# Macaron block: two top-2 expert layers around a state-space mixer

A Trainium2 kernel in raw Bass, and a series of changes to it. Each change is traced through the code, then its result is given.

The kernel sends 2048 tokens through a routed two-of-eight expert layer, a gated convolution and state-space mixer worked in chunks of 128, and a second expert layer. In each expert layer DVE's `route` computes the row lists, Pool gathers rows of `xn_dram` into the eight-slot ring `XG`, PE runs `up` and `down` over 39 slot tiles, and DVE's `relu` and `add_bias` fill the first half of each `H` tile and `YT_all`. Finished tiles go through the twelve-slot ring `YS`, Pool scatters them to `y_dram`, the sync queue loads them back as `Y`, and the two choices of each token are added to `X`. PE, ACT and DVE share eight PSUM banks, `PS[0]` to `PS[7]`. Counting semaphores with hand-computed thresholds are the only order between engines and DMAs.

## The inputs

The reference program's inputs, by name, type and shape:

~~~text
L0_attn_x: float32 [4, 512, 128]
L0_attn_in_proj_w: float32 [772, 128]
L0_attn_conv_w: float32 [512, 4]
L0_attn_conv_b: float32 [512]
L0_attn_dt_bias: float32 [4]
L0_attn_A_log: float32 [4]
L0_attn_D: float32 [4]
L0_attn_norm_w: float32 [256]
L0_attn_out_proj_w: float32 [128, 256]
L0_attn_ln_w: float32 [128]
L0_attn_ln_b: float32 [128]
L0_ffn_Wr: float32 [128, 8]
L0_ffn_br: float32 [8]
L0_ffn_W1: float32 [8, 128, 512]
L0_ffn_b1: float32 [8, 512]
L0_ffn_W2: float32 [8, 512, 128]
L0_ffn_b2: float32 [8, 128]
~~~

## The kernel

This version passes the check below. Parts that the changes do not touch are left out, as marked.

~~~python
import concourse.bass as bass
from concourse import mybir
from contextlib import ExitStack
F32 = mybir.dt.float32
F16 = mybir.dt.float16
BF16 = mybir.dt.bfloat16
I32 = mybir.dt.int32
U32 = mybir.dt.uint32
ALU = mybir.AluOpType
ACT = mybir.ActivationFunctionType
AX = mybir.AxisListType
ds = bass.ds
P = 128
BATCH, SEQ, D = 4, 512, 128
TOK = BATCH * SEQ
NT = TOK // P
NC = SEQ // P
NE, HID, KTOP = 8, 512, 2
HC = HID // P
NG = KTOP * NT
SLOT_TILES = NG + NE - 1
TRIO = 3
SLOTS = KTOP * TOK
DENSE = SLOTS // P
XG_RING, YS_RING = 8, 12
W1W = HID + HC
W2W = HC * D + 1
INNER, STATE, HEADS, HD, TAPS = 256, 128, 4, 64, 4
CONV = INNER + 2 * STATE
IC = INNER // P
VECS = NE * HC + CONV // P + IC + NE
EPS = 1e-5
LEAST_DECAY = -100.0
RSQRT_SEED = float(0x5F3759DF)
ROUND_TO_P = 1.5 * 2.0 ** 30
MID_PAIR = SLOTS // 2
ROOT_INNER = 16.0
assert ROOT_INNER ** 2 == INNER
Z0, DT0, X0 = 0, INNER, INNER + HEADS
WCOLS = 2 * INNER + 2 * STATE + HEADS
class Steps:
    def __init__(self, engine, sem):
        self.engine, self.sem, self.n = engine, sem, 0
    def done(self, instruction):
        instruction.then_inc(self.sem, 1)
        self.n += 1
    def settle(self):
        self.engine.wait_ge(self.sem, self.n)
    def link(self, instruction):
        self.done(instruction)
        self.settle()
BLOCKS = (2, 3, 0, 1, 4, 5)
def beyond(i, n):
    return not (isinstance(i, int) and i < n)
ARRIVALS = [(t,) for t in range(6)] + [(t, t + 1) for t in range(6, DENSE, 2)]
ARRIVAL_STEP = [t - 2 for t in range(6)] + [4, 5] + [(4 * p + 1) // 3 for p in range(5, DENSE // 2)]
GROUP_OF = [g for g, tiles in enumerate(ARRIVALS) for _ in tiles]
LEAVES = [(t, t + 1) for t in range(0, DENSE - 4, 2)] + [(t,) for t in range(DENSE - 4, DENSE)]
FINAL = ((0, 4), (4, 8), (8, 12), (12, 14), (14, 16))
TURN_AT = (1, 2, 5, 3, 4)
LEAVE_STEP = [tiles[-1] + NE for tiles in LEAVES]
def arrivals_at(step):
    return [g for g, at in enumerate(ARRIVAL_STEP) if at == step]
def leaves_at(step):
    return [m for m, at in enumerate(LEAVE_STEP) if at == step]
def ring_uses(u, ring):
    return len(range(u, DENSE, ring))
def row(tensor, t):
    return tensor[:, ds(t, 1), :].rearrange("p a c -> p (a c)")
def macaron_block(nc, x, in_proj_w, conv_w, conv_b, dt_bias, A_log, D_skip, norm_w, out_proj_w,
                  ln_w, ln_b, Wr, br, W1, b1, W2, b2, out):
    ctx = ExitStack()
    with ctx:
        def sb(name, shape, dt=F32):
            return ctx.enter_context(nc.sbuf_tensor(name, shape, dt))
        def sem(name):
            return ctx.enter_context(nc.semaphore(name))
        X = sb("X", [P, NT, D])
        XN = sb("XN", [P, NT, D])
        XNT = sb("XNT", [P, TOK])
# ... lines 81 to 88 left out
        WT = sb("WT", [P, WCOLS])
# ... lines 90 to 158 left out
        XG = sb("XG", [P, XG_RING, D])
# ... lines 160 to 162 left out
        H = [sb(f"H{u}", [P, HC, P]) for u in range(TRIO)]
        YT_all = sb("YT_all", [P, SLOTS + P])
        YS = sb("YS", [P, YS_RING, D])
        Y = YT_all[:, 0:SLOTS].rearrange("p (t k d) -> p t k d", k=KTOP, t=NT)
# ... lines 167 to 185 left out
        S = sb("S", [P, INNER])
# ... lines 187 to 191 left out
        O = sb("O", [P, NT, D + 1])
        res, fin = halves[:, 0, :, :], halves[:, 1, :, :]
        PS = [ctx.enter_context(nc.psum_tensor(f"PS{i}", [P, 512], F32)) for i in range(8)]
        xn_dram = nc.dram_tensor("xn_rows", [TOK, D], F32, kind="Internal").ap()
        y_dram = nc.dram_tensor("y_rows", [SLOTS, D], F32, kind="Internal").ap()
# ... lines 197 to 238 left out
        s_start = sem("s_start")
        s_gath = [sem(f"s_gath{u}") for u in range(XG_RING)]
        s_sc = [sem(f"s_sc{u}") for u in range(YS_RING)]
        s_xt = sem("s_xt")
        s_xtc = sem("s_xtc")
        s_w1 = sem("s_w1")
        s_w2 = sem("s_w2")
        s_upa = sem("s_upa")
        s_upb = sem("s_upb")
        s_ra = sem("s_ra")
        s_rb = sem("s_rb")
        s_y = sem("s_y")
        s_ytw = sem("s_ytw")
        s_yo = sem("s_yo")
        s_ysc = sem("s_ysc")
        s_yl = [sem(f"s_yl{g}") for g in range(BATCH)]
        s_gated = sem("s_gated")
        s_comb = sem("s_comb")
        s_comb_pool = sem("s_comb_pool")
        s_out = sem("s_out")
        s_sp = sem("s_sp")
        s_spe = sem("s_spe")
# ... lines 261 to 293 left out
        N_CONST = 10
        QUARTER = NG // 4
        PARTS = (1, 2, 0, 3)
        LOGIT_BANK = (2, 2, 1, 0)
        NORM_BANK = ((3, 4, 5, 6), (3, 4, 5, 3))
        TURN_BANK = (0, 5, 6, 7, 3)
        LAST_BANK = (1, 2, 4, 0, 0)
        EARLIER = NT - NC
        N_PARAMS = 13 + 2 * IC
        WR, PARAMS, WEIGHTS = 16 * 2, 16 * N_PARAMS, 16 * (1 + NE)
        def wait_xn(engine, g):
            if g in (1, 2):
                engine.wait_ge(s_xn[1], NT + g * NC)
            else:
                engine.wait_ge(s_xn[0], NC * (1 if g == 0 else 2))
        def load_outputs(engine, layer, groups):
            for u in range(YS_RING):
                engine.wait_ge(s_sc[u], 16 * ring_uses(u, YS_RING) * (layer + 1))
            rows = y_dram.rearrange("(p t k) d -> p t k d", t=NT, k=KTOP)
            for g in groups:
                tiles = slice(g * NC, (g + 1) * NC)
                engine.dma_start(Y[:, tiles, :, :].rearrange("p t k d -> p (t k d)"),
                                 rows[:, tiles, :, :].rearrange("p t k d -> p (t k d)")).then_inc(s_yl[g], 16)
        @block.sync
        def _(sp_):
            for g in range(BATCH):
                sp_.dma_start(X[:, g * NC:(g + 1) * NC, :], xf[:, g * NC:(g + 1) * NC, :]).then_inc(s_x[g], 16)
            params = [
                (vec_rows[0:NE * HC, :], b1.rearrange("e (c p) -> (e c) p", p=P)),
                (in_rows[:, 0:2, :], in_proj_w[0:INNER, :].rearrange("(c p) d -> p c d", p=P)),
                (in_rows[:, 2:6, :], in_proj_w[INNER:INNER + CONV, :].rearrange("(c p) d -> p c d", p=P)),
                (in_rows_dt[:], in_proj_w[INNER + CONV:INNER + CONV + HEADS, :]),
                (out_rows[:], out_proj_w),
                (cw[:], conv_w.rearrange("(c p) k -> p c k", p=P)),
                (vec_rows[NE * HC:NE * HC + TAPS, :], conv_b.rearrange("(c p) -> c p", p=P)),
                (vec_rows[NE * HC + TAPS:NE * HC + TAPS + IC, :], norm_w.rearrange("(c p) -> c p", p=P)),
                (vec_rows[NE * HC + TAPS + IC:VECS, :], b2),
                (dtb[:], dt_bias.partition_broadcast(P)), (alog[:], A_log.partition_broadcast(P)),
                (lnw[:], ln_w.partition_broadcast(P)), (lnb[:], ln_b.partition_broadcast(P)),
            ]
            params += [(Dch[k * HD:(k + 1) * HD, c:c + 1], D_skip[2 * c + k:2 * c + k + 1].partition_broadcast(HD))
                       for c in range(IC) for k in range(2)]
            assert len(params) == N_PARAMS
            for dst, src in params:
                sp_.dma_start(dst, src).then_inc(s_par, 16)
            for dst, src in (
                (W1S[:, :, 0:HID], W1.rearrange("e d h -> d e h")),
                *((W2S[:, e, 0:HC * D].rearrange("p (c d) -> p c d", c=HC), W2[e].rearrange("(c p) d -> p c d", p=P))
                  for e in range(NE)),
            ):
                sp_.dma_start(dst, src).then_inc(s_w, 16)
            for layer in range(2):
                load_outputs(sp_, layer, range(BATCH))
            for g in range(BATCH):
                if g < BATCH - 1:
                    sp_.wait_ge(s_comb, 2 + g + 1)
                else:
                    sp_.wait_ge(s_comb_pool, 4)
                sp_.dma_start(of[:, g * NC:(g + 1) * NC, :], X[:, g * NC:(g + 1) * NC, :]).then_inc(s_out, 16)
            sp_.wait_ge(s_out, 16 * BATCH)
        def project_bank(n, m):
            return PS[2 + m] if n == 0 and m >= TAPS else PS[m % 2]
        def projected(n, m):
            return (1, 2, 5, 6, 3, 4)[m] if n == 0 else n * 6 + m + 1
        def heads(ap):
            return ap.rearrange("p (h d) -> p h d", h=HEADS)
        def by_chunk(k, q):
            return (decay[:, k, ds(q, 1), :].rearrange("p a h -> p (a h)").unsqueeze(2)
                    .broadcast_to([P, HEADS, HD]))
        @block.gpsimd
        def _(pool):
# ... lines 365 to 389 left out
            g.iota(iota_t[:], pattern=[[P, NT]], base=0, channel_multiplier=0, **small).then_inc(s_const, 1)
            g.iota(iota_st[:], pattern=[[1, SLOT_TILES]], base=0, channel_multiplier=0, **small).then_inc(s_const, 1)
            g.iota(iota_n[:], pattern=[[-1, P]], base=0, channel_multiplier=0, **small).then_inc(s_const, 1)
            g.iota(pair[:], pattern=[[1, KTOP], [KTOP, NT]], base=-MID_PAIR,
                   channel_multiplier=NG, **small).then_inc(s_const, 1)
            g.iota(iota_a[:], pattern=[[1, DENSE], [0, NG]], base=0, channel_multiplier=0, **small).then_inc(s_iota, 1)
            def experts(layer):
                pool.wait_ge(s_xnd, 16 * BATCH * (layer + 1))
                pool.wait_ge(s_rows, layer + 1)
                for i in range(DENSE):
                    u = i % XG_RING
                    if i >= XG_RING:
                        pool.wait_ge(s_xt, layer * len(ARRIVALS) + GROUP_OF[i - XG_RING] + 1)
                    g.indirect_dma_start(out=XG[:, u, :], out_offset=None, in_=xn_dram,
                                         in_offset=bass.IndirectOffsetOnAxis(ap=rows_in[:, i:i + 1], axis=0)
                                         ).then_inc(s_gath[u], 16)
                for m, tiles in enumerate(LEAVES):
                    pool.wait_ge(s_ysc, layer * len(LEAVES) + m + 1)
                    for i in tiles:
                        u = i % YS_RING
                        g.indirect_dma_start(out=y_dram, in_=YS[:, u, :], in_offset=None,
                                             out_offset=bass.IndirectOffsetOnAxis(ap=rows_out[:, i:i + 1], axis=0)
                                             ).then_inc(s_sc[u], 16)
            def add_output(k, g_, gated):
                xb = X[:, g_ * NC:(g_ + 1) * NC, :]
                pool.wait_ge(s_gated, gated)
                return g.tensor_tensor(xb, xb, (Y1, Y2)[k][:, g_ * NC:(g_ + 1) * NC, :], ALU.add)
            def root(out, square, least, lo, hi):
                st.link(g.tensor_scalar(rv[:, lo:hi], square, least, None, ALU.add))
                return g.tensor_tensor(out[:, lo:hi], rv[:, lo:hi], minus_half[:, lo:hi], ALU.pow)
            def root0(k):
                lo, hi = k * NC, (k + 1) * NC
                pool.wait_ge(s_var0, hi)
                root(rs, mv[:, lo:hi, 1], EPS, lo, hi).then_inc(s_root0, 1)
            def join_first():
                st.link(add_output(0, 1, 1))
                add_output(1, 1, 2).then_inc(s_comb_pool, 1)
                root0(0)
                wait_xn(pool, 0)
                st.link(add_output(0, 2, 3))
                add_output(1, 2, 4).then_inc(s_comb_pool, 1)
                root0(1)
                pool.wait_ge(s_comb, 2)
                add_output(1, 3, 5).then_inc(s_comb_pool, 1)
                root0(2)
# ... lines 435 to 438 left out
            def mixer():
                def segments(q, u):
                    if beyond(q, 2):
                        pool.wait_ge(s_seg, q - 1)
                    g.tensor_tensor(seg_rhs[u][:], upto[:].unsqueeze(1).broadcast_to([P, HEADS, P]),
                                    row(la, q).unsqueeze(2).broadcast_to([P, HEADS, P]), ALU.mult).then_inc(s_segr, 1)
# ... lines 445 to 451 left out
                def squares(q, u):
                    pool.wait_ge(s_sq, q + 1)
                    g.tensor_tensor(sq[u][:, 0, :], sq[u][:, 0, :], sq[u][:, 1, :], ALU.add).then_inc(s_sqs, 1)
                pool.wait_ge(s_par, PARAMS)
                def add_bias_ahead(k):
                    for n in (2, 3):
                        wait_xn(pool, n)
                    xb = X[:, k * NC:(k + 1) * NC, :]
                    g.tensor_tensor(xb, xb, lnb[:].unsqueeze(1).broadcast_to([P, NC, D]), ALU.add).then_inc(s_lnb, 1)
                def root1(k):
                    lo, hi = FINAL[k]
                    pool.wait_ge(s_oc, hi)
                    root(rs1, O[:, lo:hi, D], INNER * EPS, lo, hi).then_inc(s_root1, 1)
                def root2(k):
                    lo, hi = FINAL[k]
                    pool.wait_ge(s_root1, k + 1)
                    pool.wait_ge(s_var2, hi)
                    root(rs2, mv2[:, lo:hi, 1], EPS, lo, hi).then_inc(s_root2, 1)
                def root3(k, ready):
                    lo, hi = FINAL[k]
                    pool.wait_ge(s_root2, k + 1)
                    pool.wait_ge(s_var3, ready)
                    root(rs, mv[:, lo:hi, 1], EPS, lo, hi).then_inc(s_root3, 1)
                def weigh(k):
                    fb = fin[:, k * NC:(k + 1) * NC, :]
                    pool.wait_ge(s_scaled, k + 1)
                    st.done(g.tensor_tensor(fb, fb, lnw[:].unsqueeze(1).broadcast_to([P, NC, D]), ALU.mult))
                def add_normed(k):
                    xb = X[:, k * NC:(k + 1) * NC, :]
                    pool.wait_ge(s_lnb, BATCH)
                    st.settle()
                    g.tensor_tensor(xb, xb, fin[:, k * NC:(k + 1) * NC, :], ALU.add).then_inc(s_added, 1)
                for k in range(BATCH):
                    add_bias_ahead(k)
                pool.wait_ge(s_la, 1)
                segments(0, 0)
                segments(1, 1)
                def batch(b, last_batch=False):
                    for c in range(NC):
                        q = b * NC + c
                        u = c % 2
                        if not (last_batch and c >= NC - 2):
                            segments(q + 2, u)
                        if beyond(q, 3):
                            squares(q - 3, 1 - u)
                        if (b, c) == (3, 0):
                            weigh(0)
                            add_normed(0)
                        mixing(q, u)
                        if 0 < c < NC - 1:
                            pool.wait_ge(s_S, b * (NC - 1) + c)
                            g.tensor_tensor(heads(S_kept[:]), heads(S[:]), by_chunk(2, q), ALU.mult).then_inc(s_kept, 1)
                        if (b, c) == (1, 3):
                            root1(0)
                        elif (b, c) == (2, 2):
                            root2(0)
                        elif (b, c) == (2, 3):
                            root1(1)
                        elif (b, c) == (3, 1):
                            root2(1)
                            root3(0, 4)
                        elif (b, c) == (3, 2):
                            weigh(1)
                            add_normed(1)
# ... lines 516 to 538 left out
        def _(pe):
# ... lines 540 to 602 left out
            def time_project(besides):
                pe.wait_ge(s_yl[0], 16)
                keep_busy(26)
                for k in range(BATCH):
                    wait_xn(pe, k)
                    turn(1, k, XN)
                    if k < 2:
                        keep_busy(2, 5)
                    if k == 0:
                        besides(0)
                    if k != 2:
                        small(1, k, PS[2], WT[:, DT0:DT0 + HEADS], HEADS)
                    if k == 0:
                        for m in (1, 4, 5):
                            besides(m)
                    elif k == 1:
                        besides(2)
                small(1, 2, PS[2], WT[:, DT0:DT0 + HEADS], HEADS).then_inc(s_small, 1)
                besides(3)
                keep_busy(16, 4)
# ... lines 623 to 633 left out
            def experts(layer):
# ... lines 635 to 647 left out
                pe.wait_ge(s_start, layer + 1)
                pe.wait_ge(s_w, WEIGHTS)
                B0, G0, L0 = layer * SLOT_TILES, layer * len(ARRIVALS), layer * len(LEAVES)
                def arrive(g):
# ... lines 652 to 659 left out
                def up(j):
                    w = j % TRIO
                    start = pe.value_load(start_i[0:1, j:j + 1], min_val=0, max_val=SLOTS)
                    pe.wait_ge(s_xtc, G0 + GROUP_OF[min(j, DENSE - 1)] + 1)
                    pe.wait_ge(s_w1, B0 + j + 1)
                    if B0 + j >= 2:
# ... lines 666 to 669 left out
                            h = 2 * half + c
                            last = mm(PS[2 + 2 * half + j % 2][:, c * P:(c + 1) * P], W1B[w][:, h * P:(h + 1) * P],
                                      XT_all[:, ds(start, P)], start=True, stop=True)
                        last.then_inc(ready, 1)
                def down(j):
                    w = j % TRIO
                    pe.wait_ge(s_w2, B0 + j + 1)
                    pe.wait_ge(s_ra, B0 + j + 1)
                    pe.wait_ge(s_rb, B0 + j + 1)
                    if B0 + j >= 2:
                        pe.wait_ge(s_ytw, B0 + j - 1)
                    for c in range(HC):
                        last = mm(PS[1 + 6 * (j % 2)][:, 0:P], W2B[w][:, c * D:(c + 1) * D], H[w][:, c, :],
                                  start=(c == 0), stop=(c == HC - 1))
                    last.then_inc(s_y, 1)
                def leave(m):
                    pe.wait_ge(s_ytw, B0 + min(LEAVES[m][-1] + NE, SLOT_TILES))
                    if L0 + m:
                        pe.wait_ge(s_ysc, L0 + m)
                    for k, i in enumerate(LEAVES[m]):
                        last = nc.tensor.transpose(PS[6][:, k * P:(k + 1) * P],
# ... lines 691 to 704 left out
            def mixer():
                def project(n, m):
                    k = BLOCKS[m]
                    if m == 0 and not beyond(n, 1):
                        pe.wait_ge(s_xnt, BATCH + 1)
                    if 2 <= m and (n or m < TAPS):
                        pe.wait_ge(s_cv, n * TAPS + (m - 1))
                    elif beyond(n, 1):
                        pe.wait_ge(s_silu, n * 6 - 1 + m)
                    w0 = X0 + k * P if k < TAPS else Z0 + (k - TAPS) * P
                    mm(project_bank(n, m)[:], WT[:, w0:w0 + P], XNT[:, ds(n * SEQ, SEQ)], start=True,
                       stop=True).then_inc(s_proj, 1)
                def segments(q, u):
                    pe.wait_ge(s_segr, q + 1)
                    if beyond(q, 1):
                        pe.wait_ge(s_es, q)
                    mm(PS[5][:], after[:], seg_rhs[u][:].rearrange("p h t -> p (h t)"), start=True,
                       stop=True).then_inc(s_seg, 1)
                def batch(b, last_batch=False):
                    first = isinstance(b, int) and b == 0
                    def s1(c):
                        q = b * NC + c
                        tile = slice(c * P, (c + 1) * P)
                        if c == 0:
                            pe.wait_ge(s_silu, 6 if first else b * 6 + TAPS)
                        if c >= 2:
                            pe.wait_ge(s_xe, b * (NC - 1) + (c - 1))
                        elif not first:
                            if c:
                                pe.wait_ge(s_xd, q - 1)
                            else:
                                pe.wait_ge(s_xe, b * (NC - 1))
                        bank = PS[2 + c % 2]
                        for i in range(IC):
                            nc.tensor.transpose(bank[:, i * P:(i + 1) * P], conv[i][:, tile], ident[:])
                        mm(bank[:, INNER:INNER + P], conv[2][:, tile], conv[3][:, tile], start=True,
                           stop=True).then_inc(s_tr, 1)
                        if c < NC - 1:
                            if not (first and c == 0):
                                pe.wait_ge(s_bt, b * (NC - 1) + c)
                            if not first and c == 0:
                                pe.wait_ge(s_oc, q - 2)
                            if not first and c == 2:
                                pe.wait_ge(s_oc, q - 3)
                            nc.tensor.transpose(PS[4][:, 2 * P:3 * P], conv[2][:, tile], ident[:]).then_inc(s_trb, 1)
                    def s2(c):
# ... lines 751 to 768 left out
                        if c < NC - 1:
# ... lines 770 to 775 left out
                            elif c == 0 and not first:
                                pe.wait_ge(s_y2, q)
                            mm(PS[7][:, INNER:2 * INNER], btok[u][:], xend[u][:], start=True, stop=True).then_inc(s_u, 1)
                    def s3(c):
                        q = b * NC + c
                        pe.wait_ge(s_yt, q + 1)
                        if not (first and c == 0):
                            pe.wait_ge(s_y2, q)
                        if c + 1 < NC - 1:
                            pe.wait_ge(s_S, b * (NC - 1) + (c + 2))
                        for i in range(IC):
                            last = nc.tensor.transpose(PS[7][:, i * P:(i + 1) * P], yt[c % 2][:, i * P:(i + 1) * P], ident[:])
                        last.then_inc(s_yT, 1)
                    s1(0)
                    if first:
                        pe.wait_ge(s_la, 1)
                        flat = la[:].rearrange("p t h -> p (t h)")
                        for k, m in enumerate((upto, after, ones)):
                            last = mm(PS[3][:, k * NT * HEADS:(k + 1) * NT * HEADS], m[:], flat, start=True, stop=True)
                        last.then_inc(s_dec, 1)
                        segments(0, 0)
                    if not last_batch:
                        project(b + 1, 0)
                    if first:
                        segments(1, 1)
                        pe.wait_ge(s_dece, 1)
                    for c in range(NC):
# ... lines 803 to 823 left out
                def project_out(q, c):
                    pe.wait_ge(s_y2, q + 1)
                    if beyond(q, 1):
                        pe.wait_ge(s_oc, q)
                    for i in range(IC):
                        mm(PS[4][:, 0:D], y2T[:, c, i, :], WoT[:, i, :], start=(i == 0), stop=(i == IC - 1))
                    pe.wait_ge(s_sqs, q + 1)
                    mm(PS[4][:, D:D + 1], sq[c % 2][:, 0, :], ones[:, 0:1], start=True, stop=True).then_inc(s_o, 1)
                time_project(lambda m: project(0, m))
                for b in range(BATCH):
                    batch(b, b == BATCH - 1)
                turn_last(1)
                project_out(NT - 2, NC - 2)
                project_out(NT - 1, NC - 1)
            pe.wait_ge(s_pool, 1)
            keep_busy(6)
# ... lines 840 to 848 left out
        def _(act):
            A = nc.scalar.activation
            st = Steps(act, s_act)
            def apply(n, tiles):
                for t in tiles:
                    A(XN[:, t, :], X[:, t, :], ACT.Identity, bias=shift[:, t:t + 1],
                      scale=rs[:, t:t + 1]).then_inc(s_xn[1], 1)
            def store(n, g):
                act.wait_ge(s_xn[1], (n // 2) * (NT + 2 * NC) + (g + 1) * NC)
                act.dma_start(xn_dram.rearrange("(p t) d -> p t d", p=P)[:, g * NC:(g + 1) * NC, :],
                              XN[:, g * NC:(g + 1) * NC, :]).then_inc(s_xnd, 16)
            def turned(n, g):
                act.wait_ge(s_lnT, BATCH * n + g + 1)
                A(XNT[:, g * SEQ:(g + 1) * SEQ], PS[NORM_BANK[n][g]][:], ACT.Copy).then_inc(s_xnt, 1)
            def first_logits():
                for g in range(BATCH):
                    turned(0, g)
                    if g == 1:
                        act.wait_ge(s_wrm, 1)
                        A(WrC[:], PS[1][:, 0:NE], ACT.Copy).then_inc(s_wrc, 1)
                act.wait_ge(s_rs, 1)
                for g in range(BATCH):
# ... lines 871 to 873 left out
                store(0, BATCH - 1)
            def time_project(besides):
                act.wait_ge(s_xnd, 16 * BATCH)
                turned(1, 0)
                besides(0)
                besides(1)
                act.wait_ge(s_rs, 2)
                apply(1, range(NC, 2 * NC))
                turned(1, 1)
                act.wait_ge(s_rs, 3)
                apply(1, range(2 * NC, 3 * NC))
                besides(2)
                turned(1, 2)
                turned(1, 3)
            def turned_last(k):
                lo, hi = FINAL[k]
                act.wait_ge(s_lnT, 2 * BATCH + TURN_AT[k])
                A(XNT[:, lo * P:hi * P], PS[TURN_BANK[k]][:, 0:(hi - lo) * P], ACT.Copy).then_inc(s_xnt, 1)
            def normed(k):
                act.wait_ge(s_nmu, k + 1)
# ... lines 894 to 991 left out
            def mixer():
                def tap(n, m):
                    k = BLOCKS[m]
                    act.wait_ge(s_proj, projected(n, m))
                    if beyond(n, 1):
                        act.wait_ge(s_silu, n * 6 - 6 + (m + 1))
                    A(acc[m][:], PS[m % 2][:], ACT.Identity, bias=cb[:, k:k + 1],
                      scale=cw[:, k, TAPS - 1:TAPS]).then_inc(s_tap, 1)
                def silu(n, m):
                    if m < TAPS:
                        act.wait_ge(s_cv, n * TAPS + (m + 1))
                        if beyond(n, 1):
                            act.wait_ge(s_yp, n * NC)
                        A(conv[BLOCKS[m]][:], acc[m][:], ACT.Silu).then_inc(s_silu, 1)
                    else:
                        act.wait_ge(s_proj, projected(n, m))
                        A(gz[:, m - TAPS, ds(n * NC, NC), :].rearrange("p c t -> p (c t)"), project_bank(n, m)[:],
                          ACT.Silu).then_inc(s_silu, 1)
# ... lines 1010 to 1017 left out
                def load_table(function):
                    A(spare[:], ones[:, 0:1], function).then_inc(s_table, 1)
                def batch(b, last_batch=False):
                    first = isinstance(b, int) and b == 0
                    def copy_b(c):
                        act.wait_ge(s_trb, b * (NC - 1) + (c + 1))
                        if c >= 2:
                            act.wait_ge(s_u, b * (NC - 1) + (c - 1))
                        elif not first:
                            act.wait_ge(s_u, b * (NC - 1))
                        A(btok[c % 2][:], PS[4][:, 2 * P:3 * P], ACT.Copy).then_inc(s_bt, 1)
                    def squares(c):
                        q = b * NC + c
                        act.wait_ge(s_y2, q + 1)
                        if not (first and c < 2):
                            act.wait_ge(s_o, q - 1)
                        A(sq[c % 2][:], y2T[:, c, :, :], ACT.Square).then_inc(s_sq, 1)
                    copy_b(0)
                    if first:
                        act.wait_ge(s_dec, 1)
                        A(decay[:].rearrange("p k t h -> p (k t h)"), PS[3][:, 0:3 * NT * HEADS],
                          ACT.Exp).then_inc(s_dece, 1)
                        decays(0, 0)
                        decays(1, 1)
                    for c in range(NC):
                        if c + 1 < NC - 1:
                            copy_b(c + 1)
                        if not last_batch:
                            tap(b + 1, c)
                            if c == 0 and not first:
                                load_table(ACT.Exp)
                        if (b, c) == (2, 2):
                            normed(0)
                        elif (b, c) == (3, 1):
                            normed(1)
                        if not (last_batch and c >= NC - 2):
                            decays(b * NC + c + 2, c % 2)
                        if c == NC - 1:
                            if not last_batch:
                                load_table(ACT.Silu)
                                for m in range(TAPS):
                                    silu(b + 1, m)
                        if c and c < NC - 1:
                            squares(c - 1)
                        if not (first and c < 2):
                            copy_out(b * NC + c - 2)
                        if (b, c) == (3, 1):
                            turned_last(0)
                    if not last_batch:
                        silu(b + 1, TAPS)
                    squares(NC - 2)
                    if not last_batch:
                        silu(b + 1, TAPS + 1)
                    squares(NC - 1)
                time_project(lambda m: tap(0, m))
                act.wait_ge(s_sp, 1)
                A(sp[1][:], sp[0][:], ACT.Exp, scale=-1.0).then_inc(s_spe, 1)
                load_table(ACT.Silu)
                tap(0, 3)
                for m in (0, 1, 2, 4, 5, 3):
                    silu(0, m)
                load_table(ACT.Exp)
                for b in range(BATCH):
                    batch(b, b == BATCH - 1)
                turned_last(1)
                copy_out(NT - 2)
# ... lines 1084 to 1100 left out
        def _(dve):
            v = nc.vector
            st = Steps(dve, s_dve)
            side = Steps(dve, s_side)
            def rsqrt(r, val, tmp, besides=None):
                k = 0
                def link(instruction):
                    nonlocal k
                    st.done(instruction)
                    if besides:
                        besides(k)
                        k += 1
                    st.settle()
# ... lines 1114 to 1139 left out
            def norm(k):
                dve.wait_ge(s_root0, k + 1)
                dve.wait_ge(s_xnd, 16 * BATCH)
                for t in range(k * NC, (k + 1) * NC):
                    v.tensor_scalar(XN[:, t, :], X[:, t, :], mv[:, t, 0:1], rs[:, t:t + 1],
                                    ALU.subtract, ALU.mult).then_inc(s_xn[0], 1)
            def input_shift(k):
                dve.wait_ge(s_root0, k + 1)
                minus_mean(k * NC, (k + 1) * NC)
# ... lines 1149 to 1170 left out
            def route(layer):
# ... lines 1172 to 1215 left out
                st.link(v.tensor_scalar(rows_out[:], PS[5][:, 0:DENSE], float(MID_PAIR), None, ALU.add))
                v.tensor_scalar(rows_in[:], rows_out[:], 1, None, ALU.logical_shift_right).then_inc(s_rows, 1)
                st.link(v.tensor_reduce(tiles_e[:], cmp16[:], AX.X, ALU.add))
                st.done(v.scalar_tensor_tensor(out=short_e[:], in0=tiles_e[:], scalar=-float(P), in1=n_e[:],
# ... lines 1220 to 1223 left out
                st.link(v.tensor_reduce(te_f[:], te_cmp[:], AX.X, ALU.add))
                v.tensor_scalar(te_i[:], te_f[:], float(NE - 1), None, ALU.min).then_inc(s_te, 1)
                st.link(v.tensor_tensor(te_cmp[:], te_cmp[:], short_e[:].unsqueeze(1).broadcast_to([P, SLOT_TILES, NE]),
                                        ALU.mult))
                st.link(v.tensor_reduce(start_f[:], te_cmp[:], AX.X, ALU.add))
                st.link(v.scalar_tensor_tensor(out=start_f[:], in0=iota_st[:], scalar=float(P), in1=start_f[:],
                                               op0=ALU.mult, op1=ALU.add))
                v.tensor_scalar(start_i[:], start_f[:], float(SLOTS), None, ALU.min).then_inc(s_start, 1)
                dve.wait_ge(s_ge, layer + 1)
                st.link(v.tensor_scalar(gr[:], ge[:], 2.0, 2.0, ALU.mult, ALU.add))
                st.link(v.reciprocal(gate[:, 0, :], gr[:]))
                st.link(v.tensor_tensor(gate[:, 1, :], gate[:, 0, :], ge[:], ALU.mult))
            def experts(layer):
                B0, G0 = layer * SLOT_TILES, layer * len(ARRIVALS)
                dve.wait_ge(s_start, layer + 1)
                dve.wait_ge(s_w, WEIGHTS)
                dve.wait_ge(s_te, layer + 1)
                dve.wait_ge(s_w1s, 1)
                def copy_xt(g):
                    dve.wait_ge(s_xt, G0 + g + 1)
                    lo, n = ARRIVALS[g][0], len(ARRIVALS[g])
                    v.tensor_copy(XT_all[:, lo * P:(lo + n) * P],
                                  PS[0][:, 0:n * P]).then_inc(s_xtc, 1)
                def relu(j):
# ... lines 1248 to 1250 left out
                    if B0 + j >= TRIO:
                        dve.wait_ge(s_y, B0 + j - TRIO + 1)
                    for c in range(2):
                        last = v.tensor_scalar(H[w][:, c, :], PS[2 + j % 2][:, c * P:(c + 1) * P],
                                               W1B[w][:, HID + c:HID + c + 1], 0.0, ALU.add, ALU.max)
                    last.then_inc(s_ra, 1)
                def add_bias(j):
                    w = j % TRIO
                    start = dve.value_load(start_i[0:1, j:j + 1], min_val=0, max_val=SLOTS)
                    dve.wait_ge(s_y, B0 + j + 1)
                    if B0 + j:
                        dve.wait_ge(s_ytw, B0 + j)
                    v.tensor_scalar(YT_all[:, ds(start, P)], PS[1 + 6 * (j % 2)][:, 0:P], W2B[w][:, HC * D:W2W], None,
                                    ALU.add).then_inc(s_ytw, 1)
                def second_weights_of(j):
                    w = j % TRIO
                    e = dve.value_load(te_i[0:1, j:j + 1], min_val=0, max_val=NE - 1)
                    if B0 + j >= TRIO:
                        dve.wait_ge(s_y, B0 + j - TRIO + 1)
                        dve.wait_ge(s_ytw, B0 + j - TRIO + 1)
                    v.tensor_copy(W2B[w][:], W2S[:, ds(e, 1), :].rearrange("p a d -> p (a d)")).then_inc(s_w2, 1)
                for j in range(TRIO):
                    second_weights_of(j)
                for step in range(-2, SLOT_TILES):
                    if 0 <= step + 1 < SLOT_TILES:
                        relu(step + 1)
                    for g in arrivals_at(step):
                        copy_xt(g)
                    if step >= 0:
                        add_bias(step)
                        if step + TRIO < SLOT_TILES:
                            second_weights_of(step + TRIO)
            def combine(layer, g):
                first_choice(layer, g)
                side.settle()
                for t in range(g * NC, (g + 1) * NC):
                    last = add_choice(1, Y2, t)
                last.then_inc(s_comb, 1)
            def add_choice(k, Yk, t):
                return v.scalar_tensor_tensor(out=X[:, t, :], in0=Yk[:, t, :], scalar=gate[:, k, t:t + 1],
                                              in1=X[:, t, :], op0=ALU.mult, op1=ALU.add)
            def first_choice(layer, g):
                dve.wait_ge(s_yl[g], 16 * (layer + 1))
                for t in range(g * NC, (g + 1) * NC):
                    side.done(add_choice(0, Y1, t))
            def time_steps(besides):
                def link(instruction):
                    st.done(instruction)
                    besides()
                    st.settle()
                dve.wait_ge(s_small, 4)
                st.link(v.tensor_tensor(dtr[:], PS[2][:, 0:NT * HEADS].rearrange("p (t h) -> p t h", h=HEADS),
                                        dtb[:].unsqueeze(1).broadcast_to([P, NT, HEADS]), ALU.add))
                v.scalar_tensor_tensor(out=sp[0][:], in0=dtr[:], scalar=-1.0, in1=dtr[:], op0=ALU.mult,
                                       op1=ALU.max).then_inc(s_sp, 1)
                dve.wait_ge(s_spe, 1)
                e, z, z2, p = sp[1][:], sp[2][:], sp[3][:], sp[4][:]
                st.link(v.tensor_scalar(z2, e, 2.0, None, ALU.add))
                st.link(v.reciprocal(z, z2))
                st.link(v.tensor_tensor(z, z, e, ALU.mult))
                st.link(v.tensor_tensor(z2, z, z, ALU.mult))
                st.link(v.tensor_scalar(p, z2, 1.0 / 17, None, ALU.mult))
                for k in (15, 13, 11, 9, 7, 5, 3):
                    link(v.scalar_tensor_tensor(out=p, in0=p, scalar=1.0 / k, in1=z2, op0=ALU.add, op1=ALU.mult))
                st.link(v.scalar_tensor_tensor(out=p, in0=p, scalar=1.0, in1=z, op0=ALU.add, op1=ALU.mult))
                st.link(v.tensor_scalar(z, dtr[:], 0.0, None, ALU.max))
                st.link(v.scalar_tensor_tensor(out=dt[:], in0=p, scalar=2.0, in1=z, op0=ALU.mult, op1=ALU.add))
                dve.wait_ge(s_w1s, 1)
                st.link(v.tensor_tensor(la[:], dt[:], expA[:].unsqueeze(1).broadcast_to([P, NT, HEADS]), ALU.mult))
                v.tensor_scalar(la[:], la[:], -1.0, LEAST_DECAY, ALU.mult, ALU.max).then_inc(s_la, 1)
            def residual(k):
                dve.wait_ge(s_root1, k + 1)
                for t in range(*FINAL[k]):
                    side.done(v.scalar_tensor_tensor(out=res[:, t, :], in0=O[:, t, 0:D], scalar=rs1[:, t:t + 1],
                                                     in1=XN[:, t, :], op0=ALU.mult, op1=ALU.add))
            def inner_statistics(k):
                side.settle()
# ... lines 1328 to 1390 left out
            def mixer():
                def by_head(tensor, q):
                    return row(tensor, q).unsqueeze(2).broadcast_to([P, HEADS, HD])
                def tap(n, m, j):
                    back = TAPS - 1 - j
                    if j == 0:
                        dve.wait_ge(s_tap, n * TAPS + (m + 1))
                    else:
                        side.settle()
                    last = v.scalar_tensor_tensor(out=acc[m][:, back:SEQ], in0=PS[m % 2][:, 0:SEQ - back],
                                                  scalar=cw[:, BLOCKS[m], j:j + 1], in1=acc[m][:, back:SEQ],
                                                  op0=ALU.mult, op1=ALU.add)
                    if j < TAPS - 2:
                        side.done(last)
                    else:
                        last.then_inc(s_cv, 1)
                def taps(n, m):
                    for j in range(TAPS - 1):
                        tap(n, m, j)
# ... lines 1410 to 1494 left out
                        residual(2)
                    d3(NC - 1)
                taps(0, 0)
                input_shift(2)
                norm(3)
                taps(0, 1)
                taps(0, 2)
                rest = list(range(TAPS - 1))
                time_steps(lambda: tap(0, 3, rest.pop(0)) if rest else None)
                assert not rest
                for b in range(BATCH):
                    batch(b, b == BATCH - 1)
            def on_arrival(t):
                if t % NC == 0:
                    dve.wait_ge(s_x[t // NC], 16)
# ... lines 1510 to 1540 left out
_INS = ["L0_attn_x", "L0_attn_in_proj_w", "L0_attn_conv_w", "L0_attn_conv_b", "L0_attn_dt_bias", "L0_attn_A_log",
        "L0_attn_D", "L0_attn_norm_w", "L0_attn_out_proj_w", "L0_attn_ln_w", "L0_attn_ln_b", "L0_ffn_Wr", "L0_ffn_br",
        "L0_ffn_W1", "L0_ffn_b1", "L0_ffn_W2", "L0_ffn_b2"]
def kernel(**inputs):
# ... lines 1545 to 1550 left out
    for name in _INS:
        a = _np.ascontiguousarray(inputs[name])
        arrays[f"in_{name}"] = a
        args.append(nc.dram_tensor(f"in_{name}", a.shape, _mybir.dt.from_np(a.dtype), kind="ExternalInput").ap())
    out = nc.dram_tensor("out_x", (BATCH, SEQ, D), F32, kind="ExternalOutput").ap()
# ... lines 1556 to 1559 left out
~~~

## The check

Each version is built for the chip and then run in the instruction-level simulator with its race detector on. The run must end, and the outputs must be finite and agree with the reference within bounds. A version can fail by a data race (a PSUM bank conflict among them), a semaphore race, a deadlock, NaN or inf, wrong values, a read of memory that it has not written, or a refusal by the build. The simulator fills memory that was never written with NaN and refuses most reads of bytes that still belong to an earlier tile.

## Change 1, to the kernel above

~~~diff
--- before.py
+++ after.py
@@ -57,6 +57,7 @@
 GROUP_OF = [g for g, tiles in enumerate(ARRIVALS) for _ in tiles]
 LEAVES = [(t, t + 1) for t in range(0, DENSE - 4, 2)] + [(t,) for t in range(DENSE - 4, DENSE)]
 FINAL = ((0, 4), (4, 8), (8, 12), (12, 14), (14, 16))
+FIRST_ROW = 5
 TURN_AT = (1, 2, 5, 3, 4)
 LEAVE_STEP = [tiles[-1] + NE for tiles in LEAVES]
 def arrivals_at(step):
@@ -243,6 +244,7 @@
         s_xtc = sem("s_xtc")
         s_w1 = sem("s_w1")
         s_w2 = sem("s_w2")
+        s_issued = sem("s_issued")
         s_upa = sem("s_upa")
         s_upb = sem("s_upb")
         s_ra = sem("s_ra")
@@ -393,22 +395,34 @@
             g.iota(pair[:], pattern=[[1, KTOP], [KTOP, NT]], base=-MID_PAIR,
                    channel_multiplier=NG, **small).then_inc(s_const, 1)
             g.iota(iota_a[:], pattern=[[1, DENSE], [0, NG]], base=0, channel_multiplier=0, **small).then_inc(s_iota, 1)
+            written = 0
+            def transfer_written(waited=True):
+                nonlocal written
+                if written and waited:
+                    pool.wait_ge(s_issued, written)
+                written += 1
             def experts(layer):
                 pool.wait_ge(s_xnd, 16 * BATCH * (layer + 1))
-                pool.wait_ge(s_rows, layer + 1)
                 for i in range(DENSE):
                     u = i % XG_RING
                     if i >= XG_RING:
                         pool.wait_ge(s_xt, layer * len(ARRIVALS) + GROUP_OF[i - XG_RING] + 1)
+                    elif i == 0 or i >= FIRST_ROW:
+                        pool.wait_ge(s_rows, layer + 1)
+                    transfer_written()
                     g.indirect_dma_start(out=XG[:, u, :], out_offset=None, in_=xn_dram,
-                                         in_offset=bass.IndirectOffsetOnAxis(ap=rows_in[:, i:i + 1], axis=0)
+                                         in_offset=bass.IndirectOffsetOnAxis(ap=rows_in[:, i:i + 1], axis=0),
+                                         engine_sem=s_issued
                                          ).then_inc(s_gath[u], 16)
                 for m, tiles in enumerate(LEAVES):
-                    pool.wait_ge(s_ysc, layer * len(LEAVES) + m + 1)
                     for i in tiles:
                         u = i % YS_RING
+                        if i == tiles[0] or (m % 2 and i < DENSE // 2):
+                            pool.wait_ge(s_ysc, layer * len(LEAVES) + m + 1)
+                        transfer_written(len(tiles) > 1)
                         g.indirect_dma_start(out=y_dram, in_=YS[:, u, :], in_offset=None,
-                                             out_offset=bass.IndirectOffsetOnAxis(ap=rows_out[:, i:i + 1], axis=0)
+                                             out_offset=bass.IndirectOffsetOnAxis(ap=rows_out[:, i:i + 1], axis=0),
+                                             engine_sem=s_issued
                                              ).then_inc(s_sc[u], 16)
             def add_output(k, g_, gated):
                 xb = X[:, g_ * NC:(g_ + 1) * NC, :]
~~~

The change paces Pool's indirect transfers with a new semaphore, `s_issued`, and places the `s_rows` and `s_ysc` waits in `experts` before selected transfers only. Two things are to be checked: whether every gather and scatter still follows the write of its `rows_in` or `rows_out` column and `YS` tile, and whether each `s_issued` threshold equals the count of transfers issued before it, including where the wait is skipped.

`route` writes `rows_out` through `st.link`, which waits for that write, and only then writes `rows_in` with `.then_inc(s_rows, 1)`; so `s_rows` at `layer + 1` stands for both tables. In `experts` the branch `elif i == 0 or i >= FIRST_ROW` places that wait before gather 0 and repeats it before gathers 5, 6 and 7. Every other transfer of the layer stands later in Pool's stream, and the Trainium skill's DMA page says a DMA's semaphore wait happens on the issuing sequencer before dispatch. For scatters, `i == tiles[0]` holds once in each of the 18 `LEAVES`, so each entry meets `layer * len(LEAVES) + m + 1` before its first tile. The extra wait at odd `m` repeats a met threshold.

`transfer_written` runs once before each transfer, and each transfer names `engine_sem=s_issued`. Its `written += 1` lies outside the `if`, so the four single-tile leaves skip the wait but are counted. A layer has 32 gathers and 32 scatters; layer 1's first gather waits for 64. Each threshold needs all earlier increments and no later one.

Verdict: it passes the check.

Result: the version passed the check.

## Change 2, on top of change 1

~~~diff
--- before.py
+++ after.py
@@ -253,6 +253,7 @@
         s_ytw = sem("s_ytw")
         s_yo = sem("s_yo")
         s_ysc = sem("s_ysc")
+        s_yh = sem("s_yh")
         s_yl = [sem(f"s_yl{g}") for g in range(BATCH)]
         s_gated = sem("s_gated")
         s_comb = sem("s_comb")
@@ -313,9 +314,11 @@
                 engine.wait_ge(s_sc[u], 16 * ring_uses(u, YS_RING) * (layer + 1))
             rows = y_dram.rearrange("(p t k) d -> p t k d", t=NT, k=KTOP)
             for g in groups:
-                tiles = slice(g * NC, (g + 1) * NC)
-                engine.dma_start(Y[:, tiles, :, :].rearrange("p t k d -> p (t k d)"),
-                                 rows[:, tiles, :, :].rearrange("p t k d -> p (t k d)")).then_inc(s_yl[g], 16)
+                for h in range(2 if g == 0 else 1):
+                    tiles = slice(g * NC + 2 * h, g * NC + 2) if g == 0 and h == 0 else slice(g * NC + 2 * h, (g + 1) * NC)
+                    engine.dma_start(Y[:, tiles, :, :].rearrange("p t k d -> p (t k d)"),
+                                     rows[:, tiles, :, :].rearrange("p t k d -> p (t k d)")).then_inc(
+                                         s_yh if g == 0 and h == 0 else s_yl[g], 16)
         @block.sync
         def _(sp_):
             for g in range(BATCH):
@@ -1295,6 +1298,19 @@
                         if step + TRIO < SLOT_TILES:
                             second_weights_of(step + TRIO)
             def combine(layer, g):
+                if g == 0:
+                    for h in range(2):
+                        dve.wait_ge((s_yh, s_yl[0])[h], 16 * (layer + 1))
+                        for t in range(2 * h, 2 * h + 2):
+                            side.done(add_choice(0, Y1, t))
+                        side.settle()
+                        for t in range(2 * h, 2 * h + 2):
+                            last = add_choice(1, Y2, t)
+                            if t < NC - 1:
+                                side.done(last)
+                    side.settle()
+                    last.then_inc(s_comb, 1)
+                    return
                 first_choice(layer, g)
                 side.settle()
                 for t in range(g * NC, (g + 1) * NC):
~~~

The change splits the load of group 0's `Y` into two transfers, signalled on a new `s_yh` and on `s_yl[0]`, and makes `combine` process that group in halves. Two things are to be checked: whether every reader of group 0's `Y` waits on the semaphore of the half it reads, and whether `s_comb` rises only after both choices are added to all four tiles.

With `NC` of 4, group 0's transfers cover `slice(0, 2)` and `slice(2, 4)`; the first adds 16 to `s_yh`, the second 16 to `s_yl[0]`. `combine` waits for `s_yh` at `16 * (layer + 1)` and reads tiles 0 and 1, then for `s_yl[0]` at the same value and reads tiles 2 and 3. Each semaphore has one transfer per layer, and layer 1's are issued only after the sync queue's `s_sc` waits for that layer. So each threshold is the full count of the transfer whose tiles are read. The printed `add_output` calls take groups 1, 2 and 3, and PE's `pe.wait_ge(s_yl[0], 16)` is still reached.

In `combine`, two first-choice adds are settled before the two second-choice adds of the same tiles. The `side.settle()` of the second half covers six adds, including both choices of tiles 0 and 1. What remains is the second choice of tile 2, counted on `side`, and that of tile 3, which carries `s_comb`. The Trainium skill's PSUM page gives VectorE a strict FIFO queue, so tile 3's add is the last of the eight.

Verdict: it passes the check.

Result: the version passed the check.

## Change 3, on top of change 2

~~~diff
--- before.py
+++ after.py
@@ -1300,7 +1300,7 @@
             def combine(layer, g):
                 if g == 0:
                     for h in range(2):
-                        dve.wait_ge((s_yh, s_yl[0])[h], 16 * (layer + 1))
+                        dve.wait_ge(s_yl[0], 32 * layer + 16 * (h + 1))
                         for t in range(2 * h, 2 * h + 2):
                             side.done(add_choice(0, Y1, t))
                         side.settle()
~~~

The change makes both halves of group 0 in `combine` wait on `s_yl[0]`, at `32 * layer + 16 * (h + 1)`, in place of `s_yh` and `s_yl[0]` in turn. Two things are to be checked: whether the transfers issued by each layer's `load_outputs` bring `s_yl[0]` to those values, and whether the first half's adds are ordered after the transfer that increments `s_yh`.

In `load_outputs` only group 0's second transfer increments `s_yl[0]`; the first, for tiles 0 and 1, increments `s_yh`. So layer 0 brings `s_yl[0]` to 16 and layer 1 could bring it to 32. With `layer` of 0, `combine` waits for 16 and then for 32.

The first wait does order tiles 0 and 1. Both transfers span 128 partitions and use all 16 engines from the same queue. By the Trainium skill's DMA page each engine's increment lands after its earlier writes, so a full 16 on the second covers the first.

The second wait cannot be met. DVE stands at `s_yl[0] >= 32`, and the missing 16 belong to layer 1's loads. The sync queue holds those behind `s_sc[0]` at 16 × 3 × 2 = 96; layer 0's scatters of tiles 0, 12 and 24 gave 48. Pool's layer 1 transfers stand behind `s_rows` at 2, whose second increment is in `route(1)` on DVE, queued behind this very `combine`. The circle closes and no engine can advance it.

Verdict: it deadlocks.

Result: the version deadlocked.

~~~text
DeadlockException: Deadlock detected!
simulate(): machine quiescent with 58 timeline(s) still parked — deadlock:
  core 0 I-105: parked on SemWait { wait: SyncWait { sync_type: semaphore, id: 155, ant_name: Some("s_sc0"), wait_mode: sem_ge_imm, wait_value: Some(96), wait_reg: None }, receive_overhead_ns: 0 }
  core 0 I-2469: parked on DeviceAcquire { device: Engine { engine: PE, component: WAIT_STAGE }, role: OTHER, parts: DeviceParts { mask: 65535, mode: 0 } }
  core 0 I-2469: parked on SemWait { wait: SyncWait { sync_type: semaphore, id: 129, ant_name: Some("s_xn_dve"), wait_mode: sem_ge_imm, wait_value: Some(4), wait_reg: None }, receive_overhead_ns: 29 }
  core 0 I-2470: parked on DeviceAcquire { device: Engine { engine: PE, component: WAIT_STAGE }, role: OTHER, parts: DeviceParts { mask: 65535, mode: 0 } }
[cut]
~~~

## Change 4, on top of change 1

~~~diff
--- before.py
+++ after.py
@@ -253,6 +253,7 @@
         s_ytw = sem("s_ytw")
         s_yo = sem("s_yo")
         s_ysc = sem("s_ysc")
+        s_yh = sem("s_yh")
         s_yl = [sem(f"s_yl{g}") for g in range(BATCH)]
         s_gated = sem("s_gated")
         s_comb = sem("s_comb")
@@ -313,9 +314,11 @@
                 engine.wait_ge(s_sc[u], 16 * ring_uses(u, YS_RING) * (layer + 1))
             rows = y_dram.rearrange("(p t k) d -> p t k d", t=NT, k=KTOP)
             for g in groups:
-                tiles = slice(g * NC, (g + 1) * NC)
-                engine.dma_start(Y[:, tiles, :, :].rearrange("p t k d -> p (t k d)"),
-                                 rows[:, tiles, :, :].rearrange("p t k d -> p (t k d)")).then_inc(s_yl[g], 16)
+                for h in range(2 if g == 0 else 1):
+                    tiles = slice(g * NC + 2 * h, g * NC + 2) if g == 0 and h == 0 else slice(g * NC + 2 * h, (g + 1) * NC)
+                    engine.dma_start(Y[:, tiles, :, :].rearrange("p t k d -> p (t k d)"),
+                                     rows[:, tiles, :, :].rearrange("p t k d -> p (t k d)")).then_inc(
+                                         s_yh if g == 0 and h == 0 else s_yl[g], 16)
         @block.sync
         def _(sp_):
             for g in range(BATCH):
~~~

The change splits the load of group 0's `Y` into two transfers, the first incrementing a new `s_yh` and the second `s_yl[0]`, and leaves `combine` and `first_choice` as they were. Two things are to be checked: whether the two `tiles` slices together cover group 0 exactly once, and whether the reads of `Y` tiles 0 and 1 are ordered after the transfer that increments `s_yh`.

For `g` of 0 the loop runs with `h` of 0 and 1. The first `tiles` is `slice(0, 2)` and the second `slice(2, 4)`, so the four tiles of group 0 are each written once. For the other groups `h` is only 0 and the slice is `g * NC` to `(g + 1) * NC`, still on `s_yl[g]`. Each layer adds 16 to `s_yl[0]`, so the thresholds `16 * (layer + 1)` in `first_choice` and 16 in PE's `time_project` are reached.

`first_choice` waits on `s_yl[0]` alone and reads tiles 0 to 3, and no printed line waits on `s_yh`. Both transfers are issued by the sync queue, first `s_yh`'s, and the slowest dimension on each side of both is the 128 partitions. By the Trainium skill's DMA page such a copy is split over all 16 engines, so no part of the second's 16 is written early by the sequencer. Each engine's increment is a strongly ordered write that lands only after every earlier write from that engine. A full 16 on `s_yl[0]` therefore has each engine's share of tiles 0 and 1 in place.

Verdict: it passes the check.

Result: the version passed the check.
